# A change to a kernel

A Trainium2 kernel in raw Bass. Each change is traced through the code before it is run; then its result is given, and at the end why.

## The inputs

From the reference program:

~~~python
kernel_name = 'mk_decoder_postln_d4_seqx_r8_d5ea24'
~~~

The reference program's inputs, by name, type and shape:

~~~text
x: float32 [32, 64, 128]
ctx_1024: float32 [32, 64, 128]
mask_1x1xSxS2_bk0: bool [1, 1, 64, 64]
mask_Bx1x1xS2_ik0: int32 [32, 1, 1, 64]
mask_1x1xSxS2_ik0: int32 [1, 1, 64, 64]
L0_attn_wq: float32 [128, 128]
L0_attn_bq: float32 [128]
L0_attn_wk: float32 [128, 128]
L0_attn_bk: float32 [128]
L0_attn_wv: float32 [128, 128]
L0_attn_bv: float32 [128]
L0_attn_wo: float32 [128, 128]
L0_attn_bo: float32 [128]
L0_xattn_Wq_c: float32 [128, 128]
L0_xattn_bq_c: float32 [128]
L0_xattn_Wk_s: float32 [128, 128]
L0_xattn_bk_s: float32 [128]
L0_xattn_Wv_s: float32 [128, 128]
L0_xattn_bv_s: float32 [128]
L0_xattn_Wq_s: float32 [128, 128]
L0_xattn_bq_s: float32 [128]
L0_xattn_Wk_c: float32 [128, 128]
L0_xattn_bk_c: float32 [128]
L0_xattn_Wv_c: float32 [128, 128]
L0_xattn_bv_c: float32 [128]
L0_xattn_Wg: float32 [128, 256]
L0_xattn_bg: float32 [128]
L0_ffn_wqkv: float32 [2, 128, 1536]
L0_ffn_q_scale: float32 [2, 64]
L0_ffn_k_scale: float32 [2, 64]
L0_ffn_wo: float32 [2, 512, 128]
L0_ffn_ln_g: float32 [2, 128]
L0_ffn_ln_b: float32 [2, 128]
L0_ffn_w1: float32 [2, 128, 682]
L0_ffn_b1: float32 [2, 682]
L0_ffn_w2: float32 [2, 341, 128]
L0_ffn_b2: float32 [2, 128]
L1_attn_wq: float32 [1024, 128]
L1_attn_w_kv_down: float32 [64, 128]
L1_attn_w_k_up: float32 [1024, 64]
L1_attn_w_v_up: float32 [1024, 64]
L1_attn_wo: float32 [128, 1024]
L1_xattn_Wq: float32 [128, 128]
L1_xattn_Wk: float32 [128, 128]
L1_xattn_Wv: float32 [128, 128]
L1_xattn_Wo: float32 [128, 128]
L1_xattn_bo: float32 [128]
L1_ffn_Wr: float32 [8, 128]
L1_ffn_br: float32 [8]
L1_ffn_W1: float32 [8, 512, 128]
L1_ffn_b1: float32 [8, 512]
L1_ffn_W2: float32 [8, 128, 512]
L1_ffn_b2: float32 [8, 128]
L2_attn_Wq: float32 [128, 128]
L2_attn_bq: float32 [128]
L2_attn_Wk: float32 [128, 128]
L2_attn_bk: float32 [128]
L2_attn_Wv: float32 [128, 128]
L2_attn_bv: float32 [128]
L2_attn_Wo: float32 [128, 128]
L2_attn_bo: float32 [128]
L2_xattn_Wq: float32 [128, 128]
L2_xattn_bq: float32 [128]
L2_xattn_Wk: float32 [128, 128]
L2_xattn_bk: float32 [128]
L2_xattn_Wv: float32 [128, 128]
L2_xattn_bv: float32 [128]
L2_xattn_Wo: float32 [128, 128]
L2_xattn_bo: float32 [128]
L2_ffn_gate_w: float32 [128, 8]
L2_ffn_gate_b: float32 [8]
L2_ffn_w1: float32 [8, 128, 512]
L2_ffn_b1: float32 [8, 512]
L2_ffn_w2: float32 [8, 512, 128]
L2_ffn_b2: float32 [8, 128]
L3_attn_Wq: float32 [128, 128]
L3_attn_bq: float32 [128]
L3_attn_Wk: float32 [128, 128]
L3_attn_bk: float32 [128]
L3_attn_Wv: float32 [128, 128]
L3_attn_bv: float32 [128]
L3_attn_Wo: float32 [128, 128]
L3_attn_bo: float32 [128]
L3_attn_token_positions: int32 [256]
L3_xattn_Wq: float32 [128, 128]
L3_xattn_bq: float32 [128]
L3_xattn_Wk: float32 [128, 128]
L3_xattn_bk: float32 [128]
L3_xattn_Wv: float32 [128, 128]
L3_xattn_bv: float32 [128]
L3_ffn_kernel: bfloat16 [128, 128]
L3_ffn_input_scale: float32 [1]
L3_ffn_kernel_scale: float32 [1]
L3_ffn_bias: bfloat16 [128]
~~~

## The kernel

This version passes the check below. Parts that the changes do not touch are left out, as marked.

~~~python
from contextlib import ExitStack
import numpy as np
import concourse.bass as bass
from concourse import mybir
F32 = mybir.dt.float32
BF16 = mybir.dt.bfloat16
FP8 = mybir.dt.float8e4
U8 = mybir.dt.uint8
I32 = mybir.dt.int32
ALU = mybir.AluOpType
ACT = mybir.ActivationFunctionType
X_AXIS = mybir.AxisListType.X
ds = bass.ds
P = 128
B, S, D = 32, 64, 128
TILES = B * S // P
SEQS = P // S
STREAMS = (0, 1)
TURNS = TILES // 2
GROUPS = TILES // 4
GT = 512
H8, HD8 = 16, 8
HID = 341
HCH = [128, 128, 85]
EXP = 8
FF = 512
FCH = FF // P
CAP = 80
EPS = 1e-5
NEG = -1e30
OFF = -1e20
BLOCKS = 12
(L0_ATTN, L0_CROSS, F0_ATTN, F0_GLU, F1_ATTN, F1_GLU, L1_ATTN, L1_CROSS, L1_MOE,
 L2_ATTN, L2_CROSS, L2_MOE, L3_ATTN, L3_CROSS, L3_FP8) = range(15)
PHASES = [1, 2, 6, 7, 8, 9, 10, 11, 12, 13, 14, 15][BLOCKS - 1]
NARROW = (L0_ATTN, L1_CROSS, L2_ATTN, L2_CROSS, L3_ATTN, L3_CROSS)
ROPED = (L0_ATTN, L3_ATTN)
GIVEN_CTX = (L0_CROSS, L1_CROSS, L2_CROSS, L3_CROSS)
PREFIX = {L0_ATTN: "a0", L0_CROSS: "x0", L1_CROSS: "x1", L2_ATTN: "a2", L2_CROSS: "x2", L3_ATTN: "a3", L3_CROSS: "x3"}
WIDE = (F0_ATTN, F1_ATTN, L1_ATTN)
GLU = (F0_GLU, F1_GLU)
ATTN = NARROW + WIDE
TILED = NARROW + WIDE + GLU + (L0_CROSS,)
FINISHED = TILED + (L2_MOE,)
KEPT = (F0_ATTN, F0_GLU, F1_ATTN)
FIRES = {
    "x_staged": TILED, "x_turned": TILED, "xT_ready": TILED,
    "projected": NARROW + (L0_CROSS,), "rope_scaled": ROPED,
    "qk_ready": NARROW + (L0_CROSS,), "values_ready": ATTN + (L0_CROSS,), "keys_spread": NARROW,
    "scores_ready": ATTN + (L0_CROSS,), "max_ready": ATTN + (L0_CROSS,), "scores_shifted": ATTN + (L0_CROSS,),
# ... lines 51 to 57 stand in the diff
    "norms_inv": (F0_ATTN, F1_ATTN), "unit_ready": (F0_ATTN, F1_ATTN),
    "dispatched_made": (L2_MOE,), "dispatch_turned": (L2_MOE,), "dispatchT_ready": (L2_MOE,),
    "q_parts": WIDE, "q_rotated": WIDE, "q_turned": WIDE, "qT_ready": WIDE,
    "k_parts": (L1_ATTN,), "k_rotated": (L1_ATTN,), "k_turned": (L1_ATTN,), "kT_ready": (L1_ATTN,),
    "v_projected": WIDE + NARROW + (L0_CROSS,),
    "h_turned": GLU, "h_stats": GLU, "h_mean": GLU, "h_var": GLU, "h_rstd": GLU, "h_normal": GLU,
    "hn_turned": GLU, "hnT_ready": GLU, "up_ready": GLU, "gelu_ready": GLU, "gated_ready": GLU,
    "outer_sum": (F1_GLU,), "res_sum": tuple(p for p in FINISHED if p not in KEPT),
    "ln_stats": tuple(p for p in FINISHED if p not in KEPT),
}
for _n in ("ln_mean", "ln_var", "ln_rstd"):
    FIRES[_n] = FIRES["ln_stats"]
STEPS = (("narrow", (L0_ATTN,)), ("cross0", (L0_CROSS,)), ("wide", (F0_ATTN,)), ("glu", (F0_GLU,)),
         ("wide", (F1_ATTN,)), ("glu", (F1_GLU,)), ("wide", (L1_ATTN,)), ("narrow", (L1_CROSS,)),
         ("moe1", (L1_MOE,)), ("narrow", (L2_ATTN, L2_CROSS)), ("moe2", (L2_MOE,)),
         ("narrow", (L3_ATTN, L3_CROSS)), ("fp8", (L3_FP8,)))
def run_phases(parts):
    for kind, phases in STEPS:
        phases = tuple(ph for ph in phases if ph < PHASES)
        if phases and kind == "narrow":
            parts[kind](phases)
        elif phases:
            parts[kind](phases[0])
def program(nc, packs, dram, out):
    with ExitStack() as ctx:
        def sb(name, shape, dt=F32):
            return ctx.enter_context(nc.sbuf_tensor(name, shape, dt))
        def sem(name):
            return ctx.enter_context(nc.semaphore(name))
        state = sb("state", [P, TILES, D])
        inner = sb("inner", [P, TILES, D])
        ctxT = sb("ctxT", [P, TILES, P])
        weights = {n: sb("w_" + n, [P if n == "scales" else ap.shape[0], ap.shape[1]]) for n, (ap, _) in packs.items()
                   if n not in ("moe1", "moe2", "alibi", "a2", "a3", "x3", "x1", "x2", "m2rows", "scales")}
        experts = sb("experts", [P, packs["moe1"][0].shape[1]])
        weights["moe1"] = weights["moe2"] = experts
        LATE = {"fa0": ("a2", "a3", "x3"), "fa1": ("x1", "x2"), "x0": ("m2rows",)}
        for early, late in LATE.items():
            first = 0
            for n in late:
                rows, cols = packs[n][0].shape
                weights[n] = weights[early][0:rows, first:first + cols]
                first += cols
        def part(pack, name):
            first, cols = packs[pack][1][name]
            return weights[pack][:, first:first + cols]
        ident = part("const", "ident")
# ... lines 105 to 115 left out
        VALUES64 = SEQS * 8 * 2 * 64
# ... lines 117 to 122 left out
        def big(s, k, cols=1024):
            at0 = s * SCRATCH + k * BIG
            return arena[:, at0:at0 + cols]
# ... lines 126 to 134 left out
        ln_bias = [sb(f"ln_bias{s}", [P, 1]) for s in STREAMS]
# ... lines 136 to 150 left out
        ps = [ctx.enter_context(nc.psum_tensor(f"ps{s}", [P, 4, 512], F32)) for s in STREAMS]
        def bank(s, b, lo=0, hi=512):
            return ps[s][:, b, lo:hi]
        def pair(s, b):
            return ps[s][:, b:b + 2, :].rearrange("p a n -> p (a n)")
        signal = {n: sem(n) for n in FIRES}
# ... lines 157 to 181 left out
            def wait(self, name, s, alone=False):
                self.eng.wait_ge(signal[name], at(name, self.ph, self.v, s))
                if alone:
                    self.eng.nop(nofuse=True)
# ... lines 186 to 206 left out
        def mm(o, lhsT, rhs, start=True, stop=True):
            return nc.tensor.matmul(o, lhsT, rhs, start=start, stop=stop, skip_group_check=True)
# ... lines 209 to 220 left out
        def turn_x_act(t, s, shifted):
# ... lines 222 to 225 left out
            nc.scalar.copy(shT[s][0:S, :], ps[s][0:S, 0, 0:P])
            up = shT[s][S:P, :].rearrange("p (b t) -> p b t", b=SEQS)
            nc.scalar.copy(up[:, :, 1:S], ps[s][S:P, 0, 0:P].rearrange("p (b t) -> p b t", b=SEQS)[:, :, 0:S - 1])\
# ... lines 229 to 237 left out
        def sum_vector(t, y, dst, ready="y_ready", outer=False, src=None):
            kept = t.ph in KEPT
            src = src if src is not None else state
            for s in STREAMS:
# ... lines 242 to 251 left out
                elif t.ph in NARROW:
                    t.wait("resid_ready", s)
# ... lines 254 to 276 left out
                    .then_inc(tile_done, 1)
        def softmax_vector(t, heads, streams=STREAMS):
            half = heads // 2
            for s in streams:
                t.wait("scores_ready", s)
                sc = ps[s][:, 2:4, 0:half * S].rearrange("p a (h k) -> p a h k", h=half)
                mx = maxima[s][:, 0:heads].rearrange("p (a h) -> p a h", a=2)
                nc.vector.reduce_max(mx, sc, X_AXIS).then_inc(signal["max_ready"], 1)
                t.wait("max_ready", s)
                nc.vector.tensor_tensor(probs(s)[:, 0:heads * S].rearrange("p (a h k) -> p a h k", a=2, h=half), sc,
                                        mx.unsqueeze(3).broadcast_to([P, 2, half, S]),
                                        ALU.subtract).then_inc(signal["scores_shifted"], 1)
        def exp_scalar(t, heads, scale, streams=STREAMS):
            n = heads * S
            for s in streams:
                t.wait("scores_shifted", s)
                nc.scalar.activation(probs(s)[:, 0:n], probs(s)[:, 0:n], ACT.Exp, scale=scale)\
                    .then_inc(signal["probs_ready"], 1)
        def probsT_scalar(t, heads):
            n = heads * S
            for s in STREAMS:
                t.wait("probs_turned", s)
                nc.scalar.copy(probsT(s)[:, 0:n], pair(s, 2)[:, 0:n]).then_inc(signal["probsT_ready"], 1)
        def turn_probs_pe(t, heads, streams=STREAMS):
            for s in streams:
                t.wait("probs_ready", s)
                for j in range(heads // 2):
                    last = nc.tensor.transpose(pair(s, 2)[:, j * P:(j + 1) * P], probs(s)[:, j * P:(j + 1) * P], ident)
                last.then_inc(signal["probs_turned"], 1)
        def roped(s):
            return big(s, 0)
        def query_key(s):
            return big(s, 1, 2 * P)
        def query8(s):
            return query_key(s)[:, 0:P]
# ... lines 312 to 318 stand in the diff
            return big(s, 6)
        def values8(s):
            return big(s, 4, 8 * 96).rearrange("p (x c) -> p x c", x=8)
        def resid(s):
            return big(s, 4)[:, 8 * 96:8 * 96 + D]
        def y_bias(k):
            return big(0, 3)[:, k * D:(k + 1) * D]
        def values_of(s, b, j):
            return values8(s)[:, b * 4 + j // 2, (j % 2) * 32:(j % 2) * 32 + 32]
        def narrow_runs(phases):
            return [p for kind, p in STEPS if kind == "narrow"].index(phases) + 1
        def biases_kept(phases):
            return sorted(NARROW).index(phases[-1]) + 1
        def has_out(ph):
            return ph != L3_CROSS
        def narrow_pool(pool):
            def run(phases):
                pool.wait_ge(ctx_loaded, 16)
                pool.wait_ge(tile_done, 2 + 16 * phases[0])
                for s in STREAMS:
                    last = nc.gpsimd.memset(big(s, 4, 8 * 96), 0.0)
                last.then_inc(values_blank, 1)
# ... lines 341 to 349 stand in the diff
                        for o in STREAMS:
                            nc.gpsimd.tensor_tensor(resid(o), tile_of(state, tail, o), y_bias(phases.index(tail.ph)),
                                                    ALU.add).then_inc(signal["resid_ready"], 1)
                    if front:
                        for s in STREAMS:
                            if middle:
                                middle.wait("scores_ready", s)
                            if front.ph != phases[0]:
                                front.wait_phase_before(s)
                            stage_pool(front, s, state, context=front.ph in GIVEN_CTX)
                    for s in STREAMS:
                        if front:
                            spread_keys(front, s)
                        if s == 0 and tail:
                            for o in STREAMS:
                                norm_pool(tail, o)
                            for o in STREAMS:
                                tail.wait("ln_rstd", o, alone=True)
                                nc.gpsimd.tensor_scalar(ln_bias[o][:, :], moments[o][:, 0:1], rstd[o][:, 0:1], -1.0,
                                                        ALU.mult, ALU.mult).then_inc(signal["ln_bias"], 1)
                pool.wait_ge(bias_kept, biases_kept(phases))
                piped3(pool, phases, body)
            return run
        def narrow_tensor(pe):
            def run(phases):
                for ph in phases:
                    pe.wait_ge(loaded[PREFIX[ph]], 16)
                if L2_ATTN in phases:
                    pe.wait_ge(loaded["alibi"], 16)
                def project(t, s):
                    ph, w = t.ph, PREFIX[t.ph]
                    src = cs[s] if ph in GIVEN_CTX else xT[s]
                    kinds = [("wq", xT[s]), ("wk", src)]
                    if ph in ROPED:
                        kinds += [("wq_swapped", xT[s]), ("wk_swapped", src)]
                    for n, (name, rhs) in enumerate(kinds):
                        last = mm(bank(s, 0, n * P, (n + 1) * P), part(w, name), rhs[:, :])
                    last.then_inc(signal["projected"], 1)
                def project_values(t, s):
                    ph, w = t.ph, PREFIX[t.ph]
                    src = cs[s] if ph in GIVEN_CTX else xT[s]
                    for par in range(2):
                        for b in range(SEQS):
                            last = mm(ps[s][par * S:(par + 1) * S, 0, b * S:(b + 1) * S],
                                      src[:, b * S:(b + 1) * S], part(w, "wv")[:, par * S:(par + 1) * S])
                    last.then_inc(signal["v_projected"], 1)
                def score(t, s):
                    ph = t.ph
                    opened = ph != L2_CROSS
                    for half in range(2):
                        if ph == L2_ATTN:
                            for n in range(3):
                                mm(bank(s, 2 + half), ident16[:, :], alibi16[:, n, half * 512:(half + 1) * 512],
                                   start=(n == 0), stop=False)
                        elif opened:
# ... lines 405 to 415 stand in the diff
                    for b in range(SEQS):
                        for odd in range(2):
                            for g in range(4):
                                j = 2 * g + odd
                                mm(ps[s][32 * g:32 * (g + 1), 1, b * S:(b + 1) * S], values_of(s, b, j),
                                   probsT(s)[:, j * P + b * S:j * P + (b + 1) * S], start=odd == 0, stop=odd == 1)
                    for odd in range(2):
                        for g in range(4):
                            j = 2 * g + odd
                            last = mm(ps[s][32 * g:32 * (g + 1), 1, P:2 * P], sum_cols[:, odd, :],
                                      probsT(s)[:, j * P:(j + 1) * P], start=odd == 0, stop=odd == 1)
                    last.then_inc(signal["mixed"], 1)
                def body(tail, middle, front):
                    for s in STREAMS:
                        if tail:
                            tail.wait("probsT_ready", s)
                            mix(tail, s)
                        if middle:
                            middle.wait("keys_spread", s)
                            project_values(middle, s)
                            score(middle, s)
                    for s in STREAMS:
                        if front:
                            if middle:
                                middle.wait("values_ready", s)
                            turn_x_pe(front, s)
                    for s in STREAMS:
                        if front:
                            front.wait("xT_ready", s)
                            project(front, s)
                        if middle:
                            turn_probs_pe(middle, H8, streams=(s,))
                        if s == 0 and tail:
                            for o in STREAMS:
                                tail.wait("heads_normal", o)
                                y = bank(o, 1, 2 * P, 3 * P)
# ... lines 452 to 460 left out
                for k, ph in enumerate(phases):
                    o, row = bank(0, 1, k * P, (k + 1) * P), {L3_CROSS: "x3_bv"}.get(ph, PREFIX[ph] + "_bo")
                    if ph not in (L1_CROSS, L3_CROSS):
                        mm(o, part(PREFIX[ph], "bv").broadcast_to([P, P]), part(PREFIX[ph], "wo"), stop=False)
                    mm(o, ones_row[:, :], part("rows", row), start=ph in (L1_CROSS, L3_CROSS))\
# ... lines 466 to 469 left out
        def narrow_scalar(act):
            def run(phases):
                for ph in phases:
                    act.wait_ge(loaded[PREFIX[ph]], 16)
                scale = float(1.0 / np.sqrt(np.float32(HD8)))
                def body(tail, middle, front):
                    if middle:
                        for s in STREAMS:
# ... lines 478 to 480 left out
                            for par in range(2):
                                rows = slice(par * S, (par + 1) * S)
                                last = nc.scalar.copy(
                                    values8(s)[rows, :, :].rearrange("p x (o c) -> p x o c", o=2)
                                    [:, :, :, par * HD8:(par + 1) * HD8],
                                    ps[s][rows, 0, 0:P].rearrange("p (x o d) -> p x o d", x=8, o=2))
# ... lines 487 to 495 left out
                    if tail:
                        for s in STREAMS:
                            tail.wait("ln_bias", s)
                            nc.scalar.activation(tile_of(state, tail, s), total[s][:, :], ACT.Identity,
                                                 bias=ln_bias[s][:, 0:1], scale=rstd[s][:, 0:1]).then_inc(tile_done, 1)
# ... lines 501 to 506 left out
        def narrow_vector(dve):
            def run(phases):
                for ph in phases:
                    dve.wait_ge(loaded[PREFIX[ph]], 16)
                def queries_and_keys(t, s):
                    ph, w = t.ph, PREFIX[t.ph]
                    t.wait("projected", s)
                    if ph in ROPED:
                        table = part("const", "rope8").rearrange("p (f t) -> p f t", f=2)
                        for n in range(4):
                            last = nc.vector.scalar_tensor_tensor(
                                out=roped(s)[:, n * P:(n + 1) * P].rearrange("p (b t) -> p b t", b=SEQS),
                                in0=bank(s, 0, n * P, (n + 1) * P).rearrange("p (b t) -> p b t", b=SEQS),
                                scalar=part(w, "bias")[:, n:n + 1],
                                in1=table[:, n // 2:n // 2 + 1, :].broadcast_to([P, SEQS, S]),
# ... lines 522 to 528 left out
                    else:
                        nc.vector.tensor_tensor(query_key(s).rearrange("p (n t) -> p n t", n=2),
                                                bank(s, 0, 0, 256).rearrange("p (n t) -> p n t", n=2),
                                                part(w, "bias").unsqueeze(2).broadcast_to([P, 2, P]), ALU.add)\
# ... lines 533 to 558 left out
        def key_rotated(s):
            return big(s, 1)
        def rope_swapped(s):
            return big(s, 2)
        def queryT(s):
            return big(s, 3)
        def keyT(s):
            return big(s, 4)
# ... lines 567 to 570 left out
        def values64(s):
            return big(s, 7, VALUES64).rearrange("p (b c a d) -> p b c a d", b=SEQS, c=8, a=2)
# ... lines 573 to 623 left out
        def wide_tensor(pe):
            def run(ph):
                heads, w = wide_heads(ph), wide_pack(ph)
                half = heads // 2
                pe.wait_ge(loaded[w], 16)
                def score(t, s):
# ... lines 630 to 634 left out
                    for k in range(2):
                        mm(bank(s, 2 + k, 0, half * S), ident16[:, :],
                           causal16[:, :].unsqueeze(1).broadcast_to([P, half, S]), stop=False)
                    keys = keyT(s) if ph == L1_ATTN else queryT(s)[:, 512:1024]
                    for j in range(half):
                        for par in range(2):
                            rows = slice(par * S, (par + 1) * S)
                            for b in range(SEQS):
                                cols = slice(j * P + b * S, j * P + (b + 1) * S)
                                last = mm(ps[s][b * S:(b + 1) * S, 2 + par, j * S:(j + 1) * S],
                                          queryT(s)[rows, cols], keys[rows, cols], start=False)
                    last.then_inc(signal["scores_ready"], 1)
                def turn(t, s, source, done, first=0):
                    for j in range(8):
                        last = nc.tensor.transpose(pair(s, first)[:, j * P:(j + 1) * P], source[:, j * P:(j + 1) * P], ident)
                    last.then_inc(signal[done], 1)
                def project(t, s):
                    rows = xT[s] if ph == L1_ATTN else shT[s]
                    wq = part(w, "wqk")
                    for k in range(2):
                        last = mm(bank(s, k), rows[:, :], wq[:, k * 512:(k + 1) * 512])
                    last.then_inc(signal["q_projected"], 1)
                def project_values(t, s):
                    for par in range(2):
                        for b in range(SEQS):
                            o = pair(s, 0 if ph == L1_ATTN else 2)[par * S:(par + 1) * S, b * half * S:(b + 1) * half * S]
                            wv = part(w, "wv")[:, par * half * S:(par + 1) * half * S]
# ... lines 662 to 666 left out
                def mix(t, s):
                    t.wait("probsT_ready", s)
                    for c in range(half):
                        for b in range(SEQS):
# ... lines 671 to 674 left out
                def turn_heads(t, s):
                    t.wait("heads_normal", s)
                    for j in range(half):
# ... lines 678 to 680 left out
                def output(t, s):
                    t.wait("headsT_ready", s)
                    for j in range(half):
                        last = mm(bank(s, 3, 0, P), headsT(s)[:, j * P:(j + 1) * P],
                                  part(w, "wo")[:, j * D:(j + 1) * D], start=(j == 0), stop=(j == half - 1))
                    last.then_inc(signal["y_ready"], 1)
                def both(back, front):
# ... lines 688 to 694 left out
                    if front:
                        for s in STREAMS:
                            front.wait("xT_ready", s)
                            mm(ps[s][0:S, 1, 0:P], part(w, "down"), xT[s][:, :])\
# ... lines 699 to 731 left out
                def three(tail, middle, front):
                    if tail:
                        for s in STREAMS:
                            tail.wait_last(s)
                            tail.wait("q_rotated", s)
                            turn(tail, s, roped(s), "q_turned", first=2)
# ... lines 738 to 765 left out
        def wide_scalar(act):
            def run(ph):
                heads = wide_heads(ph)
                half = heads // 2
                def queries(t, first):
                    for s in STREAMS:
                        t.wait("q_turned", s)
                        nc.scalar.copy(queryT(s), pair(s, first)).then_inc(signal["qT_ready"], 1)
                def values(t, first):
                    for s in STREAMS:
                        t.wait("v_projected", s)
                        for par in range(2):
                            rows = slice(par * S, (par + 1) * S)
                            last = nc.scalar.copy(values64(s)[rows, :, 0:half, par, :],
                                                  pair(s, first)[rows, 0:SEQS * half * S]
                                                  .rearrange("p (b c d) -> p b c d", b=SEQS, c=half))
                        last.then_inc(signal["values_ready"], 1)
                def heads_turned(t):
                    for s in STREAMS:
                        t.wait("heads_turned", s)
                        nc.scalar.copy(headsT(s)[:, 0:half * P], pair(s, 2)[:, 0:half * P])\
                            .then_inc(signal["headsT_ready"], 1)
                def both(back, front):
                    if front:
                        for s in STREAMS:
                            turn_x_act(front, s, shifted=False)
                        for s in STREAMS:
                            front.wait("latent_projected", s)
                            nc.scalar.copy(latentT[s], ps[s][0:S, 1, 0:P]).then_inc(signal["latent_ready"], 1)
# ... lines 795 to 835 left out
        def wide_vector(dve):
            def run(ph):
                heads = wide_heads(ph)
                tables = {F0_ATTN: rope_f[0], F1_ATTN: rope_f[1]}.get(ph)
                tables = part("const", "rope64") if tables is None else tables[:, :]
                tables = tables.rearrange("p (f n d) -> p f n d", f=2, n=2)
                def rotate(x, straight, swapped):
                    def table(f, lo, hi):
                        return tables[:, f, :, lo:hi].unsqueeze(2).broadcast_to([P, 2, 8, hi - lo])
# ... lines 845 to 849 left out
                def units(t):
# ... lines 851 to 857 left out
                    for s in STREAMS:
                        t.wait("norms_inv", s)
                        nc.vector.tensor_tensor(key_rotated(s).rearrange("p (h d) -> p h d", h=16),
                                                pair(s, 0).rearrange("p (h d) -> p h d", h=16),
                                                inv_norm[s][:, :].unsqueeze(2).broadcast_to([P, 16, 64]),
# ... lines 863 to 869 left out
                def row_sums(t):
                    for s in STREAMS:
                        t.wait("probs_ready", s)
                        nc.vector.reduce_sum(row_sum[s][:, 0:heads],
                                             probs(s)[:, 0:heads * S].rearrange("p (h k) -> p h k", h=heads), X_AXIS)\
                            .then_inc(signal["sums_ready"], 1)
                    for s in STREAMS:
                        t.wait("sums_ready", s)
                        nc.vector.reciprocal(inv_sum[s][:, 0:heads], row_sum[s][:, 0:heads])\
                            .then_inc(signal["sums_inverted"], 1)
                def normal_heads(t):
                    for s in STREAMS:
                        t.wait("mixed", s)
                        t.wait("sums_inverted", s)
                        nc.vector.tensor_tensor(
                            mixed_heads(s)[:, 0:heads * 64].rearrange("p (h d) -> p h d", h=heads),
                            pair(s, 2)[:, 0:heads * 64].rearrange("p (h d) -> p h d", h=heads),
                            inv_sum[s][:, 0:heads].unsqueeze(2).broadcast_to([P, heads, 64]), ALU.mult)\
# ... lines 888 to 934 left out
        def gelu_out(s):
            return big(s, 0, 3 * P)
        def gated_out(s):
            return big(s, 1, 3 * P)
# ... lines 939 to 956 left out
        def glu_tensor(pe):
            def run(ph):
                w = glu_pack(ph)
                pe.wait_ge(loaded[w], 16)
                def body(back, front):
                    for s in STREAMS:
                        if back:
                            back.wait("hnT_ready", s)
                            for side in range(2):
                                first = 0 if side else HID
                                for n, k in enumerate(HCH):
                                    last = mm(ps[s][0:k, 1 + side, n * P:(n + 1) * P],
                                              part(w, "w1")[:, first + n * P:first + n * P + k], xT[s][:, :])
# ... lines 970 to 977 left out
                    if back:
                        for s in STREAMS:
# ... lines 980 to 984 left out
                            mm(bank(s, 3, 0, P), ones_row[:, :], part("rows", w + "_b2"), start=False)\
# ... lines 986 to 993 left out
        def glu_scalar(act):
            def run(ph):
                w = glu_pack(ph)
                act.wait_ge(loaded[w], 16)
                def body(back, front):
                    for s in STREAMS:
                        if back:
                            back.wait("up_ready", s)
                            for n, k in enumerate(HCH):
                                last = nc.scalar.activation(gelu_out(s)[0:k, n * P:(n + 1) * P],
                                                            ps[s][0:k, 1, n * P:(n + 1) * P], ACT.Gelu,
# ... lines 1005 to 1016 left out
        def glu_vector(dve):
            def run(ph):
# ... lines 1019 to 1021 left out
                def gated(t):
                    for s in STREAMS:
                        t.wait("gelu_ready", s)
                        for n, k in enumerate(HCH):
                            last = nc.vector.scalar_tensor_tensor(
                                out=gated_out(s)[0:k, n * P:(n + 1) * P], in0=ps[s][0:k, 2, n * P:(n + 1) * P],
# ... lines 1028 to 1056 left out
        def both_qk(s):
            return big(s, 0, 512)
        def both_values(s):
            return big(s, 1, SEQS * 2 * D).rearrange("p (b w d) -> p b w d", b=SEQS, w=2)
        def both_probs(s):
            return big(s, 2, 2 * S)
        def both_probsT(s):
            return big(s, 3, P)
        def both_mixed(s):
            return big(s, 4, 2 * D)
# ... lines 1067 to 1083 left out
        def cross0_tensor(pe):
            def run(ph):
# ... lines 1086 to 1092 left out
                def project_values(t, s):
                    for way, (name, src) in enumerate((("wv_s", cs[s]), ("wv_c", xT[s]))):
                        for b in range(SEQS):
                            o = ps[s][way * S:(way + 1) * S, 0, (1 + b) * P:(2 + b) * P]
                            mm(o, src[:, b * S:(b + 1) * S], part("x0", name), stop=False)
                            last = mm(o, ones_row[:, 0:S], part("rows", "x0_b" + name[1:]), start=False)
                    last.then_inc(signal["v_projected"], 1)
                def score(t, s):
                    for way in range(2):
                        for b in range(SEQS):
                            q, k = (both_qk(s)[:, (2 * way + n) * P + b * S:(2 * way + n) * P + (b + 1) * S]
                                    for n in range(2))
                            last = mm(ps[s][b * S:(b + 1) * S, 2, way * S:(way + 1) * S], q, k)
                    last.then_inc(signal["scores_ready"], 1)
                def mix(t, s):
                    t.wait("values_ready", s, alone=True)
                    t.wait("probsT_ready", s, alone=True)
                    for b in range(SEQS):
                        last = mm(ps[s][b * S:(b + 1) * S, 3, 0:2 * D], both_probsT(s)[:, b * S:(b + 1) * S],
                                  both_values(s)[:, b, :, :].rearrange("p w d -> p (w d)"))
                    last.then_inc(signal["mixed"], 1)
                def gate_logits(t, s):
# ... lines 1115 to 1117 left out
                    mm(bank(s, 3, 0, P), ones_row[:, :], part("rows", "x0_bg"), start=False)\
                        .then_inc(signal["y_ready"], 1)
                def body(tail, middle, front):
# ... lines 1121 to 1148 left out
                    if tail:
                        for s in STREAMS:
                            tail.wait("gate_exp", s)
                piped3(pe, (ph,), body)
            return run
        def cross0_scalar(act):
            def run(ph):
# ... lines 1156 to 1162 left out
                def body(tail, middle, front):
                    if middle:
                        for s in STREAMS:
# ... lines 1166 to 1168 left out
                            for way in range(2):
                                rows = slice(way * S, (way + 1) * S)
                                last = nc.scalar.copy(both_values(s)[rows, :, way, :],
                                                      ps[s][rows, 0, P:3 * P].rearrange("p (b d) -> p b d", b=SEQS))
# ... lines 1173 to 1185 left out
                    if tail:
                        for s in STREAMS:
                            tail.wait("y_ready", s)
                            nc.scalar.activation(gate[s][:, :], bank(s, 3, 0, P), ACT.Exp, scale=-1.0)\
                                .then_inc(signal["gate_exp"], 1)
# ... lines 1191 to 1194 left out
        def cross0_vector(dve):
            def run(ph):
                dve.wait_ge(loaded["x0"], 16)
                dve.wait_ge(tile_done, 2 + 16 * ph)
                def normal_heads(t, s):
                    t.wait("mixed", s)
                    t.wait("sums_inverted", s)
                    nc.vector.tensor_tensor(both_mixed(s).rearrange("p (w d) -> p w d", w=2),
                                            bank(s, 3, 0, 2 * D).rearrange("p (w d) -> p w d", w=2),
                                            inv_sum[s][:, 0:2].unsqueeze(2).broadcast_to([P, 2, D]), ALU.mult)\
                        .then_inc(signal["heads_normal"], 1)
                def shift(t, s):
# ... lines 1207 to 1210 left out
                    nc.vector.tensor_tensor(both_probs(s).rearrange("p (w k) -> p w k", w=2), sc,
                                            maxima[s][:, 0:2].unsqueeze(2).broadcast_to([P, 2, S]),
                                            ALU.subtract).then_inc(signal["scores_shifted"], 1)
                def bias_qk(t, s):
                    t.wait("projected", s)
                    nc.vector.tensor_tensor(both_qk(s).rearrange("p (n t) -> p n t", n=4),
                                            bank(s, 1).rearrange("p (n t) -> p n t", n=4),
                                            part("x0", "bias").unsqueeze(2).broadcast_to([P, 4, P]), ALU.add)\
# ... lines 1219 to 1224 left out
                def sums(t):
                    for s in STREAMS:
                        t.wait("probs_ready", s)
                        nc.vector.reduce_sum(sq_sum[s][:, 0:2], both_probs(s).rearrange("p (w k) -> p w k", w=2),
                                             X_AXIS).then_inc(signal["sums_ready"], 1)
                    for s in STREAMS:
                        t.wait("sums_ready", s)
                        nc.vector.reciprocal(inv_sum[s][:, 0:2], sq_sum[s][:, 0:2]).then_inc(signal["sums_inverted"], 1)
                def mix_paths(t):
                    for s in STREAMS:
                        t.wait("gate_exp", s)
                        nc.vector.tensor_scalar(gate[s][:, :], gate[s][:, :], 1.0, None, ALU.add)\
                            .then_inc(signal["gate_den"], 1)
                    for s in STREAMS:
                        t.wait("gate_den", s)
                        nc.vector.reciprocal(gate[s][:, :], gate[s][:, :]).then_inc(signal["gate_ready"], 1)
                    for s in STREAMS:
                        t.wait("gate_ready", s)
# ... lines 1243 to 1268 left out
        def carver():
            used = [0]
            def carve(cols, rows=P, dt=F32):
# ... lines 1272 to 1274 left out
                view = arena[0:rows, used[0] - words:used[0]]
# ... lines 1276 to 1284 left out
        g_onehotT = carve(GT, rows=EXP)
# ... lines 1286 to 1316 left out
        def group_logits(pe, use, g, pack, bias):
            pe.wait_ge(gs["g_xT"], 4 * use + 1 + g)
            for tt in range(4):
                o = bank(1, 3, tt * EXP, (tt + 1) * EXP)
                mm(o, g_xT[:, tt * P:(tt + 1) * P], part(pack, "wr"), stop=False)
                last = mm(o, ones_row[:, :], part("rows", bias), start=False)
# ... lines 1323 to 1340 left out
        def moe1_tensor(ph):
# ... lines 1342 to 1360 left out
            def body(g, following):
                pe.wait_ge(gs["g_onehot"], 1 + g)
                for tt in range(4):
                    last = nc.tensor.transpose(ps[1][0:EXP, 3, tt * P:(tt + 1) * P],
# ... lines 1365 to 1383 left out
        def moe1_scalar(ph):
            act = scalar_engine
            act.wait_ge(loaded["moe1"], 16)
            def body(g, following):
                act.wait_ge(gs["g_oneturned"], 1 + g)
                nc.scalar.copy(g_onehotT, ps[1][0:EXP, 3, :]).then_inc(gs["g_onehotT"], 1)
# ... lines 1390 to 1401 left out
        def moe1_vector(ph):
# ... lines 1403 to 1405 left out
            def wide4(x):
                return x.unsqueeze(2).broadcast_to([P, 4, EXP])
            def first_best(g):
# ... lines 1409 to 1414 left out
                nc.vector.tensor_tensor(four(g_eq), four(g_eq), part("const", "falling").unsqueeze(1)
                                        .broadcast_to([P, 4, EXP]), ALU.mult).then_inc(gs["g_rank"], 1)
# ... lines 1417 to 1422 left out
            def body(g, following):
# ... lines 1424 to 1427 left out
                for e in range(EXP):
# ... lines 1429 to 1433 left out
                    for tt in range(4):
                        cols = slice(tt * D, (tt + 1) * D)
# ... lines 1436 to 1456 left out
        dispatchT = [carve(EXP * P, rows=CAP) for _ in STREAMS]
        slotsT = carve(EXP * CAP)
        hidden80 = [carve(FCH * CAP) for _ in range(2)]
        expert_out = carve(EXP * D, rows=CAP)
# ... lines 1461 to 1480 left out
        def moe2_tensor(ph):
# ... lines 1482 to 1492 left out
            for t in range(TILES - 1):
                last = mm(count[:, (t + 1) * EXP:], ones16, onehot16[:, t * EXP:(t + 1) * EXP].unsqueeze(1)
                          .broadcast_to([P, TILES - 1 - t, EXP]), start=False)
            last.then_inc(cm["c_counts"], 1)
            for half in range(2):
                last = mm(bank(0, half, 0, 320), zero512[:, 0:P], zero512[:, 0:320], stop=False)
            last.then_inc(cm["c_dispatched"], 2)
            with pe.Fori(0, TURNS) as turn:
                for s in STREAMS:
                    pe.wait_ge(cm["c_staged"], turn * 2 + s + 1)
                    pe.wait_ge(cm["c_made"], turn * 2 + s + 1)
                    for half in range(2):
                        last = mm(bank(0, half, 0, 320), xs[s][:, :], dispatch[s][:, half * 320:(half + 1) * 320],
# ... lines 1506 to 1517 left out
            for e in range(EXP):
# ... lines 1519 to 1521 left out
                o = ps[1][0:CAP, e // 4, (e % 4) * D:(e % 4 + 1) * D]
# ... lines 1523 to 1544 left out
        def moe2_scalar(ph):
# ... lines 1546 to 1552 left out
            nc.scalar.copy(slotsT.rearrange("p (a n) -> p a n", a=2), ps[0][:, 0:2, 0:320]).then_inc(cm["c_slotsT"], 1)
# ... lines 1554 to 1570 left out
        def moe2_vector(ph):
# ... lines 1572 to 1579 left out
            def spread(x):
                return x.unsqueeze(2).broadcast_to([P, TILES, EXP])
            def make_dispatch(tile, s, count, chosen):
                nc.vector.tensor_tensor(at_slot[s], part("const", "slot"),
                                        slot_all[:, ds(tile, 1)].broadcast_to([P, CAP]), ALU.is_equal)\
                    .then_inc(cm["c_slot"], 1)
                dve.wait_ge(cm["c_slot"], count)
                return nc.vector.tensor_tensor(
                    dispatch[s].rearrange("p (e c) -> p e c", e=EXP),
                    chosen[:, ds(tile * EXP, EXP)].unsqueeze(2).broadcast_to([P, EXP, CAP]),
                    at_slot[s].unsqueeze(1).broadcast_to([P, EXP, CAP]), ALU.mult)
# ... lines 1591 to 1597 left out
            nc.vector.tensor_copy(upto16, part("const", "upto"))
# ... lines 1599 to 1607 left out
            then(nc.vector.tensor_tensor(tiled(rank_all), tiled(rank_all), part("const", "falling").unsqueeze(1)
                                         .broadcast_to([P, TILES, EXP]), ALU.mult))
# ... lines 1610 to 1649 left out
        def fp8_tensor(ph):
            pe = tensor_engine
            turned = ps[0][:, 0, :].bitcast(BF16)
# ... lines 1653 to 1663 left out
        def fp8_scalar(ph):
            act = scalar_engine
            with act.Fori(0, GROUPS) as g:
                act.wait_ge(fs["f_turned"], g + 1)
                nc.scalar.copy(q_xT, ps[0][:, 0, :].bitcast(BF16)[:, 0:GT]).then_inc(fs["f_turned_copy"], 1)
        def fp8_vector(ph):
# ... lines 1670 to 1712 left out
            def body(g, following):
# ... lines 1714 to 1720 left out
                then(nc.vector.tensor_tensor(sum16.rearrange("p (t d) -> p t d", t=4),
                                             y16.rearrange("p (t d) -> p t d", t=4),
                                             bias8.unsqueeze(1).broadcast_to([P, 4, D]), ALU.add))
# ... lines 1724 to 1730 left out
        def _(sp):
            sp.dma_start(weights["const"][:, :], packs["const"][0]).then_inc(loaded["const"], 16)
            sp.dma_start(weights["a0"][:, :], packs["a0"][0]).then_inc(loaded["a0"], 16)
            sp.dma_start(state[:, :, :], dram["x"].rearrange("(t p) d -> p t d", p=P)).then_inc(x_loaded, 16)
            sp.dma_start(weights["rows"][:, :], packs["rows"][0]).then_inc(loaded["rows"], 16)
            sp.dma_start(weights["scales"][:, :], packs["scales"][0][0].partition_broadcast(P))\
                .then_inc(loaded["scales"], 16)
            sp.dma_start(own_u8[:, :], dram["own"].unsqueeze(0).broadcast_to([SEQS, S, S])).then_inc(masks_loaded, 16)
            sp.dma_start(mask_int[:, :], dram["seq"].unsqueeze(0).broadcast_to([SEQS, S, S])).then_inc(masks_loaded, 16)
            for b in range(SEQS):
# ... lines 1741 to 1745 left out
            for early, done in (("x0", L0_CROSS), ("fa0", F0_ATTN), ("fa1", F1_ATTN)):
# ... lines 1747 to 1776 left out
        def _(pe):
            pe.wait_ge(loaded["const"], 16)
            pe.wait_ge(loaded["rows"], 16)
# ... lines 1780 to 1792 left out
        def _(dve):
            dve.wait_ge(loaded["const"], 16)
# ... lines 1795 to 1803 left out
            for l in range(2):
                nc.vector.tensor_tensor(rope_f[l][:, :], part("const", "rope_xpos"),
# ... lines 1806 to 1809 left out
            nc.vector.tensor_copy(causal16[:, :], part("const", "causal")).then_inc(setup_done, 1)
            dve.wait_ge(setup_done, 1)
            nc.vector.tensor_tensor(pads16[:, :, :], pads16[:, :, :],
                                    seq_add[:, :].unsqueeze(1).broadcast_to([P, TILES, S]), ALU.min)
            for par in range(2):
                for odd in range(2):
                    first = odd * 16 + par * HD8
                    last = nc.vector.memset(sum_cols[par * S:(par + 1) * S, odd, first:first + HD8], 1.0)
# ... lines 1818 to 1820 left out
            narrow, wide, glu = narrow_vector(dve), wide_vector(dve), glu_vector(dve)
            cross0 = cross0_vector(dve)
            run_phases({"narrow": narrow, "cross0": cross0, "wide": wide, "glu": glu, "moe1": moe1_vector,
                        "moe2": moe2_vector, "fp8": fp8_vector})
def rope8_table():
    f = np.arange(P) % HD8
    theta = np.arange(S, dtype=np.float32)[None, :] / np.exp(
        2.0 * (f // 2).astype(np.float32) / HD8 * np.log(10000.0)).astype(np.float32)[:, None]
    cos, sin = np.cos(theta), np.sin(theta)
    sign = np.where(f % 2 == 0, -1.0, 1.0)[:, None]
    return np.concatenate([cos, sin * sign], axis=1).astype(np.float32)
def rope64_table(xpos):
    half = np.arange(0, 64, 2, dtype=np.float32)
    t = (np.arange(P) % S).astype(np.float32)
    freqs = np.tile(t[:, None] * (1.0 / 10000.0 ** (half / 64)).astype(np.float32)[None, :], (1, 2))
    cos, sin = np.cos(freqs), np.sin(freqs)
    sin = np.concatenate([-sin[:, :32], sin[:, 32:]], axis=1)
    scale = 1.0
    if xpos:
        base = (half + 0.4 * 64) / (1.4 * 64)
        scale = np.tile(base[None, :] ** ((t - S // 2) / 32.0)[:, None], (1, 2))
    return np.concatenate([cos * scale, cos / scale, sin * scale, sin / scale], axis=1).astype(np.float32)
def alibi_table():
    slopes = (2.0 ** -0.5) ** np.arange(1, H8 + 1)
    diff = np.arange(S)[None, :] - (np.arange(P) % S)[:, None]
    full = slopes[None, :, None] * diff[:, None, :] * np.sqrt(HD8)
    rest = full.reshape(P, H8 * S).astype(np.float32)
    parts = []
    for _ in range(3):
        top = (rest.view(np.uint32) & 0xFFFF0000).view(np.float32)
        parts.append(top)
        rest = rest - top
    future = np.broadcast_to((diff > 0)[:, None, :], (P, H8, S)).reshape(P, H8 * S)
    parts[0] = np.where(future, np.float32(NEG), parts[0]).astype(np.float32)
    return np.concatenate(parts, axis=1)
# ... lines 1856 to 1862 stand in the diff
            "slot": np.tile(np.arange(CAP, dtype=np.float32), (P, 1)),
            "upto": (p[:, None] <= p[None, :]).astype(np.float32)}
def by_parity(w, heads, d):
    return w.reshape(w.shape[0], heads // 2, 2, d).transpose(0, 2, 1, 3).reshape(w.shape[0], heads * d)
def chunked(w):
    n = w.shape[0] // P
    return w.reshape(n, P, w.shape[1]).transpose(1, 0, 2).reshape(P, n * w.shape[1])
def rows_to(a, n):
    out = np.zeros((n,) + a.shape[1:], a.dtype)
    out[:a.shape[0]] = a
    return out
def layout(i):
    swap = np.arange(D) ^ 1
    def narrow(wq, wk, wv, wo=None, bq=None, bk=None, bv=None, rope=False):
        out = {"wq": wq.T, "wk": wk.T, "wv": by_parity(wv.T, H8, HD8)}
        if wo is not None:
            out["wo"] = wo.T
        if bq is not None:
            out["bv"] = bv[:, None]
            rows = [bq, bk]
            if rope:
                out |= {"wq_swapped": wq[swap].T, "wk_swapped": wk[swap].T}
                rows += [bq[swap], bk[swap]]
            out["bias"] = np.stack(rows, axis=1)
        return out
    def named(prefix, names):
        return [i[prefix + n] for n in names.split()]
    packs = {"const": constants()}
    packs["a0"] = narrow(*named("L0_attn_", "wq wk wv wo bq bk bv"), rope=True)
    x0 = {n: i["L0_xattn_" + n] for n in ("Wq_c", "Wk_s", "Wv_s", "Wq_s", "Wk_c", "Wv_c", "Wg")}
    packs["rows"] = {"a0_bo": i["L0_attn_bo"], "x0_bv_s": i["L0_xattn_bv_s"], "x0_bv_c": i["L0_xattn_bv_c"],
                     "x0_bg": i["L0_xattn_bg"], "fg0_b2": i["L0_ffn_b2"][0], "fg1_b2": i["L0_ffn_b2"][1],
                     "x1_bo": i["L1_xattn_bo"], "a2_bo": i["L2_attn_bo"], "x2_bo": i["L2_xattn_bo"],
                     "a3_bo": i["L3_attn_bo"], "x3_bv": i["L3_xattn_bv"],
                     "m1_br": i["L1_ffn_br"], "m2_bg": i["L2_ffn_gate_b"], }
    packs["rows"] = {n: a[None] for n, a in packs["rows"].items()}
# ... lines 1899 to 1927 left out
    packs["moe2"] = {"w1": i["L2_ffn_w1"].transpose(1, 0, 2).reshape(D, EXP * FF),
                     "w2": i["L2_ffn_w2"].reshape(EXP, FCH, P, D).transpose(2, 0, 1, 3).reshape(P, EXP * FCH * D),
                     "b1": i["L2_ffn_b1"].reshape(EXP * FCH, P).T, "wr": i["L2_ffn_gate_w"],
                     "pad": np.zeros((P, D), np.float32)}
# ... lines 1932 to 1936 left out
def kernel(**inputs):
# ... lines 1938 to 1946 left out
    for name, parts in layout(i).items():
        where, first = {}, 0
        for part, a in parts.items():
            where[part] = (first, a.shape[1])
            first += a.shape[1]
        whole = np.concatenate(list(parts.values()), axis=1)
        if name == "alibi":
            whole = whole.astype(i["L3_ffn_kernel"].dtype)
# ... lines 1955 to 1959 left out
    dram["pads"] = declare("pads", i["mask_Bx1x1xS2_ik0"].reshape(TILES, SEQS, S))
# ... lines 1961 to 1967 left out
~~~

## The check

Each version is built for the chip and then run in the instruction-level simulator with its race detector on. The run must end, and the outputs must be finite and agree with the reference within bounds. A version can fail by a data race, a semaphore race, a deadlock, NaN or inf, wrong values, a read of memory that it has not written, or a refusal by the build. The simulator fills memory that was never written with NaN and refuses most reads of bytes that still belong to an earlier tile.

## Change 1, to the kernel above

~~~diff
--- before.py
+++ after.py
@@ -51,7 +51,7 @@
     "probs_ready": ATTN + (L0_CROSS,), "probs_turned": ATTN + (L0_CROSS,), "probsT_ready": ATTN + (L0_CROSS,),
     "mixed": ATTN + (L0_CROSS,), "sums_inverted": ATTN + (L0_CROSS,), "heads_normal": ATTN + (L0_CROSS,),
     "heads_turned": WIDE + (L0_CROSS,), "headsT_ready": WIDE + (L0_CROSS,), "y_ready": FINISHED,
-    "resid_ready": NARROW, "ln_bias": NARROW, "sums_ready": WIDE + (L0_CROSS,), "gate_exp": (L0_CROSS,), "gate_den": (L0_CROSS,), "gate_ready": (L0_CROSS,),
+    "resid_ready": NARROW, "even_quarters": NARROW, "ln_bias": NARROW, "sums_ready": WIDE + (L0_CROSS,), "gate_exp": (L0_CROSS,), "gate_den": (L0_CROSS,), "gate_ready": (L0_CROSS,),
     "paths_diff": (L0_CROSS,), "diff_gated": (L0_CROSS,), "y_mixed": (L0_CROSS,),
     "q_projected": WIDE, "k_projected": (L1_ATTN,), "latent_projected": (L1_ATTN,), "latent_ready": (L1_ATTN,),
     "shift_kept": (F0_ATTN, F1_ATTN), "squares": (F0_ATTN, F1_ATTN), "norms_sq": (F0_ATTN, F1_ATTN), "norms_floor": (F0_ATTN, F1_ATTN),
@@ -312,7 +312,7 @@
         def key8(s):
             return query_key(s)[:, P:2 * P]
         def keys_wide(s):
-            return big(s, 2)
+            return big(s, 2, 512)
         def probs(s):
             return big(s, 5)
         def probsT(s):
@@ -341,9 +341,9 @@
                 def spread_keys(t, s):
                     t.wait("qk_ready", s)
                     nc.gpsimd.tensor_tensor(
-                        keys_wide(s).rearrange("p (b h t) -> p b h t", b=SEQS, h=8),
-                        key8(s).rearrange("p (b t) -> p b t", b=SEQS).unsqueeze(2).broadcast_to([P, SEQS, 8, S]),
-                        part("const", "own_head").unsqueeze(1).unsqueeze(3).broadcast_to([P, SEQS, 8, S]),
+                        keys_wide(s).rearrange("p (b h t) -> p b h t", b=SEQS, h=4),
+                        key8(s).rearrange("p (b t) -> p b t", b=SEQS).unsqueeze(2).broadcast_to([P, SEQS, 4, S]),
+                        part("const", "own_head").unsqueeze(1).unsqueeze(3).broadcast_to([P, SEQS, 4, S]),
                         ALU.mult).then_inc(signal["keys_spread"], 1)
                 def body(tail, middle, front):
                     if tail:
@@ -405,11 +405,15 @@
                             table = {L1_CROSS: own16, L3_CROSS: pads_tile[s]}.get(ph, causal16)
                             mm(bank(s, 2 + half), ident16[:, :], table[:, :].unsqueeze(1).broadcast_to([P, 8, S]),
                                stop=False)
-                    for half in range(2):
-                        rows = slice(half * S, (half + 1) * S)
+                    for quarter in (0, 2, 1, 3):
+                        rows, first = slice(quarter * 32, (quarter + 1) * 32), quarter % 2 * 256
+                        if quarter == 1:
+                            last.then_inc(signal["even_quarters"], 1)
+                            t.wait("even_quarters", s)
                         for b in range(SEQS):
-                            last = mm(ps[s][b * S:(b + 1) * S, 2 + half, :], query8(s)[rows, b * S:(b + 1) * S],
-                                      keys_wide(s)[rows, b * 512:(b + 1) * 512], start=not opened)
+                            last = mm(ps[s][b * S:(b + 1) * S, 2 + quarter // 2, first:first + 256],
+                                      query8(s)[rows, b * S:(b + 1) * S],
+                                      keys_wide(s)[rows, b * 256:(b + 1) * 256], start=not opened)
                     last.then_inc(signal["scores_ready"], 1)
                 def mix(t, s):
                     t.wait("values_ready", s)
@@ -1856,7 +1860,7 @@
 def constants():
     p = np.arange(P)
     causal = np.where(np.arange(S)[None, :] <= (p % S)[:, None], 0.0, NEG).astype(np.float32)
-    own_head = (((p // HD8) % 8)[:, None] == np.arange(8)[None, :]).astype(np.float32)
+    own_head = (((p // HD8) % 4)[:, None] == np.arange(4)[None, :]).astype(np.float32)
     return {"ident": np.eye(P, dtype=np.float32), "causal": causal, "own_head": own_head, "rope8": rope8_table(),
             "rope64": rope64_table(False), "rope_xpos": rope64_table(True),
             "falling": np.tile(np.arange(EXP, 0, -1, dtype=np.float32), (P, 1)),
~~~

### Trace

1. The hunks, in diff order.
 - `FIRES` gains `"even_quarters": NARROW`, so one more semaphore in `signal`.
 - `keys_wide(s)` shrinks from `big(s, 2)` (1024 columns) to `big(s, 2, 512)`.
 - `spread_keys` (Pool) writes `(b h t)` with h=4 instead of 8, and broadcasts `own_head` over 4.
 - `score` in `narrow_tensor`: two 64-row halves become four 32-row quarters in order 0, 2, 1, 3, each writing 256 columns of bank 2 or 3. An increment and a wait of `even_quarters` stand before quarter 1.
 - `constants()`: `own_head` becomes [128, 4] with `(p // HD8) % 4`.

2. Does the new semaphore count agree with its waits? `signal = {n: sem(n) for n in FIRES}` creates it. `wait` compares with `at(name, self.ph, self.v, s)`; `at` itself is left out. The increment occurs once for every `score(t, s)`, in all six NARROW phases, since it sits outside the `if ph == L2_ATTN` branches. That is the pattern of `keys_spread`, also `NARROW` and also once per phase, turn and stream. Stream 0 of a turn increments before stream 1, as both calls stand in `for s in STREAMS`. In a run with two phases `middle` carries its own `ph` and `v`. The tables agree. `FIRES` held 68 names and now holds 69, against the 256 semaphores on the core, of which some are reserved; the others are mostly out of view, but one more is small.

3. Are the columns of `keys_wide` right? The size is SEQS*4*64 = 2*4*64 = 512, which equals `big(s, 2, 512)`. Batch b occupies columns b*256 to (b+1)*256. The matmul reads `keys_wide(s)[rows, b * 256:(b + 1) * 256]`, so b=0 gives 0:256 and b=1 gives 256:512. Everything read is written by the same Pool instruction, and `middle.wait("keys_spread", s)` precedes `score`. No old width is left in the printed readers.

4. The Pool operands: output [P, 2, 4, 64]. `key8(s)` is [P, 2, 64], unsqueezed at 2 and broadcast to [P, 2, 4, 64]. `own_head` is [P, 4], unsqueezed at 1 and 3 to [P, 1, 4, 1] and broadcast to the same shape. All three lie in SBUF. The constant is 4 wide, because the pack loop records `(first, a.shape[1])` from the array. Later parts shift by four fp32 columns and stay 4-byte aligned. The only printed reader of `own_head` is this one.

5. Does the head mask select the right head? Partition p belongs to head p // 8.
 - Quarter 0, rows 0:32: heads 0..3, mod 4 gives 0..3.
 - Quarter 1, rows 32:64: heads 4..7 give 0..3.
 - Quarter 3, rows 96:128: heads 12..15 give 0..3.
 Inside one quarter each local slot has exactly one head of eight rows, and the contraction covers only that quarter's rows, so nothing of a neighbouring quarter leaks in.

6. Where do the scores land? Head H=4q+h goes to bank 2+q//2, column (q%2)*256 + h*64.
 - Head 5: bank 2, column 256+64=320. Before: 5*64=320.
 - Head 10: q=2, h=2, bank 3, column 128. Before: (10-8)*64=128.
 - Head 15: bank 3, column 256+192=448. Before: 7*64=448.
 Layout is unchanged, so `alibi16`, the mask tables and `softmax_vector`, which reads `ps[s][:, 2:4, 0:512]`, still match. The four quarters times two batches cover both banks on all 128 partitions.

7. Accumulation bits. For opened phases, the mask or alibi matmul starts the bank over all 512 columns and 128 partitions with `stop=False`; quarters then use `start=not opened`, which is False, and add. For L2_CROSS `opened` is False and each matmul has start=True. Quarter 1, b=0 then clears the bits of bank 2, partitions 0:64, where quarter 0's scores already stand. Is quarter 0 lost? The Trainium skill's PSUM page states that the first-matmul flag clears bits and leaves data, and nothing adds to columns 0:256 afterwards. `project` does the same thing with two starting matmuls, four in the `ROPED` phases, at columns `n * P` of bank 0. Closed.

8. Do different row tiles meet in one bank? The row tiles start at 0, 32, 64 and 96. The skill's PSUM page says that writes from different row tiles into one bank × quadrant collide when concurrent, so each adjacent pair needs a look.
 - Quarter 0 (row 0, bank 2) beside quarter 2 (row 64, bank 3): different banks.
 - Quarter 2 (bank 3) beside quarter 1 (row 32, bank 2): different banks.
 - Quarter 1 (bank 2) beside quarter 3 (row 96, bank 3): different banks.
 - Quarter 0 against quarter 1, both bank 2, and quarter 2 against quarter 3, both bank 3: these would be the fault.
 At quarter 1 `last` is quarter 2's b=1 matmul. It receives the increment, and `t.wait("even_quarters", s)` stands before the first quarter 1 matmul. An increment attached to a matmul fires at its completion. Quarter 0 was issued earlier, and the skill's TensorE page says matmuls start and complete in program order, so quarter 0 is finished too. The wait covers both pairs.
 Within a quarter, b=0 and b=1 share a row tile and write partitions 0:64 and 64:128, which is no row-tile conflict.

9. What of the mask matmuls before the quarters? They contract 128 rows into banks 2 and 3, and quarter 0 follows into bank 2. They occupy the whole row range rather than a different row tile of the 32-row mode; they complete in program order. The measured collision concerned row tiles of one tiling mode. After quarter 3, stream 1 goes on in `ps[1]`, and after stream 1 come transposes into bank 0, so no bank is shared with the neighbour behind.

10. Can the wait hang the engine? Its increment is on a matmul issued earlier in the same stream, and that matmul depends on nothing after the wait. First trip: stream 0's quarter 2 increments, then the wait is met. The increment is attached to the object before the wait is emitted, and it is that instruction's only increment; `scores_ready` goes on quarter 3, b=1. No cycle.

11. Is a matmul with K=32, M=64, N=256 legal? `query8(s)[rows, ...]` and `keys_wide(s)[rows, ...]` both start at partition 32q, and the skill's TensorE page allows tile rows at 0, 32, 64 and 96. The output begins at partition 0 or 64. The tile shape of up to 32 rows by 64 columns already occurs in `mm(o, ones_row[:, 0:S], ...)`, K=1 and M=64, at output partitions 0 and 64. N=256 fp32 is 1 KiB and stays in one bank, at offset 0 or 1 KiB. Row start 96 with K=32 ends at 128.

12. Does the consumer still wait for everything? `scores_ready` is on the last-issued matmul, quarter 3, b=1. By completion in program order all sixteen-head scores are complete. The softmax on DVE, and Pool's reuse gate `middle.wait("scores_ready", s)`, are covered as before. The next `spread_keys` of a stream comes after that wait, so `keys_wide` is not overwritten under a reading matmul.

13. Weighing. The riskiest new access is quarter 1 writing bank 2 from row tile 32 after quarter 0 wrote it from row tile 0; it is closed by `last.then_inc(signal["even_quarters"], 1)` with `t.wait("even_quarters", s)`. Head layout, mask, flags and counts agree. What remains is the unseen `at` and the builder's treatment of row start 96. The forecast is a pass.

Verdict before the run: it passes the check (chance of passing: 88 in 100).

### Result

The version passed the check. It also gave the right result on a Trainium2 chip.

## Why change 1 passed

A near version failed with a data race:

~~~text
PsumBankConflict: PSUM bank conflict (core 0): PE WRITE(ps0) and the earlier PE WRITE(ps0) both use PSUM bank 2, partitions 0-31, and nothing orders them: the earlier instruction is PE instruction #19 and engine PE is only synchronized with PE instructions through #8. PSUM collision: two Tensor Engine matmuls from different row tiles (stationary operands at SBUF partitions 0 and 32, tiling mode 32x64) write the same PSUM bank quadrant (partitions 0-63 and 0-63) without ordering. The PE array runs different row tiles of one tiling mode concurrently; on trn2 this is NRT error 1004 (PSUM_COLLISION) at 4 or more fp32 columns per matmul and silently wrong sums at 1-2 columns.
[cut]
~~~

From that version to this one:

~~~diff
--- before.py
+++ after.py
@@ -52,5 +52,5 @@
     "mixed": ATTN + (L0_CROSS,), "sums_inverted": ATTN + (L0_CROSS,), "heads_normal": ATTN + (L0_CROSS,),
     "heads_turned": WIDE + (L0_CROSS,), "headsT_ready": WIDE + (L0_CROSS,), "y_ready": FINISHED,
-    "resid_ready": NARROW, "ln_bias": NARROW, "sums_ready": WIDE + (L0_CROSS,), "gate_exp": (L0_CROSS,), "gate_den": (L0_CROSS,), "gate_ready": (L0_CROSS,),
+    "resid_ready": NARROW, "even_quarters": NARROW, "ln_bias": NARROW, "sums_ready": WIDE + (L0_CROSS,), "gate_exp": (L0_CROSS,), "gate_den": (L0_CROSS,), "gate_ready": (L0_CROSS,),
     "paths_diff": (L0_CROSS,), "diff_gated": (L0_CROSS,), "y_mixed": (L0_CROSS,),
     "q_projected": WIDE, "k_projected": (L1_ATTN,), "latent_projected": (L1_ATTN,), "latent_ready": (L1_ATTN,),
@@ -408,4 +408,7 @@
                     for quarter in (0, 2, 1, 3):
                         rows, first = slice(quarter * 32, (quarter + 1) * 32), quarter % 2 * 256
+                        if quarter == 1:
+                            last.then_inc(signal["even_quarters"], 1)
+                            t.wait("even_quarters", s)
                         for b in range(SEQS):
                             last = mm(ps[s][b * S:(b + 1) * S, 2 + quarter // 2, first:first + 256],
~~~

The weak place is one bank written from two row tiles. In `for quarter in (0, 2, 1, 3)`, quarters 0 and 1 read rows 0:32 and 32:64, and both write bank 2; quarters 2 and 3 do the same in bank 3 from rows 64 and 96. The column halves differ, but the Trainium skill's PSUM page forbids two row tiles in one bank × quadrant at once, and the array runs row tiles concurrently.

`last.then_inc(signal["even_quarters"], 1)` is on quarter 2's b=1 matmul, and `t.wait("even_quarters", s)` precedes quarter 1. Matmuls complete in issue order by the skill's TensorE page, so the one wait covers quarters 0 and 2. The order 0, 2, 1, 3 makes every neighbouring pair without a wait use different banks.

The near version has that order but no wait. Its message names `ps0` bank 2, stationary partitions 0 and 32, output partitions 0-63, with PE synchronized only through #8 while the earlier write is #19. Those partitions identify quarters 0 and 1 at b=0. Interleaving alone is therefore not an ordering for the checker. The near version on a chip: not run. Before the change, rows 0:64 wrote bank 2 and rows 64:128 wrote bank 3, so the two row tiles never shared a bank.

The trace in hindsight. The forecast was right. Step 8 decided it: it named both conflicting pairs and closed them with the increment on quarter 2's last matmul and the wait before quarter 1. Recounted: 68 names in `FIRES` before and 69 after, 512 columns in `keys_wide`, and heads 5, 10 and 15 at columns 320, 128 and 448. Step 2 rested on the left-out `at`, and step 9 on the left-out body of `turn_x_pe`. The passing run settles the count of `even_quarters` and the legality of row start 96 for the build and the checker; the correct chip result supports both there.

To carry over. When a matmul's contraction is split into more row tiles of one tiling mode, list which row tiles write each PSUM bank × quadrant, and check for a semaphore wait or an explicit drain between any two that share one, even where their columns are disjoint and other matmuls stand between them.
